# A change to a kernel

A Trainium2 kernel in raw Bass. Each change is traced through the code before it is run; then its result is given, and at the end why.

## The inputs

From the reference program:

~~~python
kernel_name = 'mk_xattn_ffn_d1_seqx_r8_15c625'
~~~

The reference program's inputs, by name, type and shape:

~~~text
x: float32 [64, 128, 128]
ctx_1024: float32 [64, 120, 128]
mask_BxS2_bf0: bool [64, 120]
L0_xattn_wq: float32 [128, 128]
L0_xattn_bq: float32 [128]
L0_xattn_wk: float32 [128, 128]
L0_xattn_bk: float32 [128]
L0_xattn_wv: float32 [128, 128]
L0_xattn_bv: float32 [128]
L0_xattn_wo: float32 [128, 128]
L0_xattn_bo: float32 [128]
L0_ffn_gate_w: float32 [128, 8]
L0_ffn_bias: float32 [8]
L0_ffn_up_w: float32 [8, 128, 512]
L0_ffn_up_b: float32 [8, 512]
L0_ffn_down_w: float32 [8, 512, 128]
L0_ffn_down_b: float32 [8, 128]
L0_ffn_sw_up: float32 [128, 512]
L0_ffn_sb_up: float32 [512]
L0_ffn_sw_down: float32 [512, 128]
L0_ffn_sb_down: float32 [128]
~~~

## The kernel

This version passes the check below. Parts that the changes do not touch are left out, as marked.

~~~python
from contextlib import ExitStack
import numpy as np
import concourse.bass as bass
from concourse import mybir
F32 = mybir.dt.float32
F32R = mybir.dt.float32r
BF16 = mybir.dt.bfloat16
U8 = mybir.dt.uint8
I32 = mybir.dt.int32
ALU = mybir.AluOpType
ACT = mybir.ActivationFunctionType
AX = mybir.AxisListType
NB, LQ, LK, D = 64, 128, 120, 128
NE, FF = 8, 512
GB = 4
NG = NB // GB
T = GB * LQ
TK = GB * LK
BIG = float(2.0 ** 100)
EPS = 1e-5
SCALE = float(1.0 / np.sqrt(8.0))
TOK = NB * LQ
NT = 2 * TOK // T + NE - 1
REGION = TOK + T
XROWS = NE * REGION + (NE - 1) * T
RW = 140
R_W, R_ID = 128, 136
WW = 2064
W_UPL, W_DNH, W_DNL, W_UPB, W_DNB, W_OH = 512, 1024, 1536, 2048, 2052, 2056
PORTIONS = ((0, 4), (4, 8), (8, 12), (12, 14), (14, 16))
PORTION_OF = [p for p, (a, z) in enumerate(PORTIONS) for _ in range(a, z)]
PB = 4 * max(z - a for a, z in PORTIONS)
EARLY = 6
TILES = ([("shared", n) for n in range(EARLY)] + [("routed", r) for r in range(NT)]
         + [("shared", n) for n in range(EARLY, NG)])
R0 = EARLY
LATE0 = EARLY + NT
NX, NP, NR, RG, NWT, NXT, NWS, NYO, NF = 5, 8, 3, 5, 4, 3, 4, 3, 3
C_ID, C_TRIL, C_CAUS, C_ONES, C_PRIO, C_MJ, C_SEL = 0, 128, 256, 384, 512, 520, 524
C_BASE, C_TAU, C_EO, C_REG, C_N = 540, 548, 588, 597, 606
RANK, SCAN = 18, 14
def constants():
    c = np.zeros((128, C_N), np.float32)
    p = np.arange(128)
    c[:, C_ID:C_ID + 128] = np.eye(128)
    c[:, C_TRIL:C_TRIL + 128] = p[:, None] <= p[None, :]
    c[:LK, C_CAUS:C_CAUS + 128] = np.where(p[:LK, None] > p[None, :], -BIG, 0.0)
    c[LK, C_CAUS:C_CAUS + 128] = 1.0
    j = np.arange(4)[:, None]
    c[:, C_ONES:C_ONES + 128] = (np.arange(32)[None, :] // 8 == j).astype(np.float32).reshape(-1)
    c[:, C_PRIO:C_PRIO + 8] = 8.0 - np.arange(8)
    c[:, C_MJ:C_MJ + 4] = (p[:, None] // 8) % 4 == np.arange(4)
    c[:, C_SEL:C_SEL + 16] = (p[:, None] % 32) // 2 == np.arange(16)
    c[:, C_BASE:C_BASE + 8] = REGION * np.arange(8) - 1
    c[:, C_TAU:C_TAU + NT] = np.arange(NT)
    c[:, C_EO:C_EO + 9] = 128 * np.minimum(np.arange(9), 7)
    c[:, C_REG:C_REG + 9] = REGION * np.arange(9)
    return c
def ids():
    p = np.arange(128, dtype=np.int32)[:, None]
    return np.concatenate([p + 128 * np.arange(NB, dtype=np.int32), TOK + 4 * p + np.arange(4, dtype=np.int32)], 1).astype(np.int32)
def stage_order():
    plan = []
    def at(slot, stage, n, i=0):
        time = 7.0 * slot if slot <= 64 else 448 + 4.0 * (slot - 64)
        plan.append((time, len(plan), stage, n, i))
# ... lines 67 to 115 left out
    for ti, (kind, n) in enumerate(TILES):
        def on(k, stage, i=0, ti=ti):
            plan.append((t0 + step * (4 * ti + k), len(plan), stage, ti, i))
# ... lines 119 to 132 left out
        if kind == "routed":
            on(8.8, "yo")
            on(8.9, "add")
        elif ti < R0:
            on(8.8, "yo")
            on(8.9, "acc_w")
        else:
            on(8.8, "finT")
# ... lines 141 to 143 left out
            if 0 <= e < EARLY:
                on(6.0, "f_load", 1)
                on(9.8, "finE")
                on(9.9, "out", 1)
    return [(s, n, i) for _, _, s, n, i in sorted(plan)]
EMPTIES = {"xT": ("xTs", 1), "k": ("k", 1), "q": ("q", 1), "V": ("V", 1), "A": ("A", 4), "nmT": ("R", 1),
           "B": ("B", 4), "PV": ("norm", 1), "wo": ("x1", 1), "x2T": ("x2Ts", 1), "router": ("router", 1),
           "rank": ("place", 1), "up": ("gelu", 1), "down": ("ye", 1), "t_xT": ("t_xs", 1), "yT": ("yo", 1), "bo": ("bo", 1), "vis": ("vis", 1)}
def bank_table(order):
    spare, table = [(i, None) for i in range(8)], {}
    freed_by = {v: k for k, (v, _) in EMPTIES.items()}
    freed_by["finT"] = "yT"
    for stage, n, i in [("vis", 0, 0), ("bo", 0, 0)] + order:
        if stage in EMPTIES and not (stage == "down" and i):
            table[stage, n, i] = [spare.pop(0) for _ in range(EMPTIES[stage][1])]
        if stage in freed_by and not (stage == "R" and i < 3):
            had = (freed_by[stage], n, 0 if stage == "R" else i)
            for g, (b, _) in enumerate(table.get(had, [])):
                spare.append((b, had + (g,)))
    return table
def xattn_moe_kernel(nc, x, ctxT, mask, maskT, wqT, wkT, wvT, woT, bqT, bkT, bvT, bo, gate_w, gbias,
                     up_w, down_w, wtail, sw_up, sb_upT, sw_down, sb_downT, consts, idc, out):
    m_dram = nc.dram_tensor("m_scratch", (NB, LK), BF16, kind="Internal").ap()
    x1_dram = nc.dram_tensor("x1_scratch", (TOK, D), F32, kind="Internal").ap()
    xs_dram = nc.dram_tensor("xs_scratch", (XROWS, RW), F32, kind="Internal").ap()
    acc_dram = nc.dram_tensor("acc_scratch", (TOK + T, D), F32, kind="Internal").ap()
    w_dram = nc.dram_tensor("w_scratch", (NE * 128, WW), F32, kind="Internal").ap()
    order = stage_order()
    bank_of = bank_table(order)
    fins = [(s, n) for s, n, _ in order if s in ("finT", "finE")]
    fin_of = {key: f for f, key in enumerate(fins)}
    def fin_group(f):
        stage, ti = fins[f]
        return TILES[ti][1] if stage == "finT" else ti - LATE0 - 2
    with ExitStack() as ctx:
        def sb(name, shape, dt=F32):
            return ctx.enter_context(nc.sbuf_tensor(name, shape, dt))
        def sem(name):
            return ctx.enter_context(nc.semaphore(name))
        def f(ap):
            return ap.bitcast(F32)
        banks = [ctx.enter_context(nc.psum_tensor(f"bank{i}", [128, 512], F32)) for i in range(8)]
        con = sb("con", [128, C_N])
# ... lines 187 to 190 left out
        idt = sb("idt", [128, NB + 4], I32)
# ... lines 192 to 204 left out
        poison = sb("poison", [128, NB])
        pz = sb("pz", [128, NB])
        pt_ = sb("pt_", [128, 2])
# ... lines 208 to 211 left out
        bqk = sb("bqk", [128, 2])
# ... lines 213 to 234 left out
        R_ = [sb(f"R{i}", [128, 4, 128], F32R) for i in range(NR)]
        rs = sb("rs", [128, 128])
        on = sb("on", [128, 128])
        oc = sb("oc", [128, 1])
        oT_ = [sb(f"oT{i}", [128, 128]) for i in range(2)]
        x2t = sb("x2t", [128, NG, T])
        er = sb("er", [128, NB, NE])
        s1 = sb("s1", [128, PB, NE])
# ... lines 243 to 246 left out
        m1 = sb("m1", [128, PB])
        m2 = sb("m2", [128, PB])
        pm = sb("pm", [128, PB])
        run = sb("run", [128, NE])
# ... lines 251 to 267 left out
        padc = sb("padc", [128, 4, RW])
        zero = x2t[:, 14, :]
# ... lines 270 to 274 left out
        ws_ = [sb(f"ws{i}", [128, 4]) for i in range(NWS)]
        ti_ = [sb(f"ti{i}", [128, 4], I32) for i in range(NWS)]
        am = sb("am", [128, 4])
        ar = sb("ar", [128, 4])
        with ExitStack() as attention:
            def asb(name, shape, dt=F32):
                return attention.enter_context(nc.sbuf_tensor(name, shape, dt))
# ... lines 282 to 288 left out
        def room(name, floats, used):
            if floats > used:
                sb(name, [128, floats - used])
# ... lines 292 to 298 left out
        yo_ = [sb(f"yo{i}", [128, 4, 128]) for i in range(NYO)]
        fa_ = [sb(f"fa{i}", [128, GB, 128]) for i in range(NF)]
        room("room_v", 2 * 16 * 160, (NYO + NF) * T)
        fx_ = [sb(f"fx{i}", [128, GB, 128]) for i in range(NF)]
        room("room_p", NP * 512, NF * T)
        xt_ = [sb(f"xt{i}", [128, 4, RW]) for i in range(NXT)]
        wt_ = [sb("wt0", [128, WW], F32R)]
# ... lines 306 to 310 left out
        d_con, d_small, d_vis, d_km8, d_km, d_mk, d_sh, d_wtl, d_z, d_trash = map(
            sem, ("d_con", "d_small", "d_vis", "d_km8", "d_km", "d_mk", "d_sh", "d_wtl", "d_z", "d_trash"))
# ... lines 313 to 315 left out
        d_stg, d_wst, d_pad, d_add = map(sem, ("d_stg", "d_wst", "d_pad", "d_add"))
        d_accw = [sem(f"d_accw{i}") for i in range(NYO)]
# ... lines 318 to 320 left out
        d_f = [sem(f"d_f{i}") for i in range(NF)]
        d_out = [sem(f"d_out{i}") for i in range(NF)]
        p_set, p_vz, p_rs1, p_rs2, p_xb, p_cut, p_wl, p_lo = map(
            sem, ("p_set", "p_vz", "p_rs1", "p_rs2", "p_xb", "p_cut", "p_wl", "p_lo"))
        v_set, v_id, v_bm, v_bob, v_km, v_vis, v_poi = map(sem, ("v_set", "v_id", "v_bm", "v_bob", "v_km", "v_vis", "v_poi"))
# ... lines 326 to 328 left out
        v_top, v_pos, v_idx, v_bar, v_tab = map(sem, ("v_top", "v_pos", "v_idx", "v_bar", "v_tab"))
        v_xl, v_id2, v_wm, v_ws, v_lo, v_ye, v_yo, v_fa, v_fin = map(
            sem, ("v_xl", "v_id2", "v_wm", "v_ws", "v_lo", "v_ye", "v_yo", "v_fa", "v_fin"))
# ... lines 332 to 337 left out
        SCATTERS = [sum(2 * 4 * (z - a) for p, (a, z) in enumerate(PORTIONS) if p % 2 == par) for par in range(2)]
        block = ctx.enter_context(nc.Block())
        @block.sync
        def _(e):
            def load_x(n):
                e.dma_start(x_[n % NX][:, :, :], x[GB * n:GB * n + GB].rearrange("b q d -> q b d")).then_inc(d_x[n % NX], 16)
            def load_ctx(n):
                e.dma_start(cx_[n % 2][:, :], ctxT[:, TK * n:TK * n + TK]).then_inc(d_cx[n % 2], 16)
# ... lines 346 to 348 left out
            for dst, src in ((wk[:, :], wkT), (wq[:, :], wqT), (wv[:, :], wvT), (wo[:, :], woT), (gw[:, :], gate_w),
                             (gb[:, :], gbias), (bv[:, :], bvT), (bob[:, :], bo.partition_broadcast(128)),
                             (bqk[:, 0:1], bqT), (bqk[:, 1:2], bkT), (idt[:, :], idc)):
                e.dma_start(dst, src).then_inc(d_small, 16)
            e.dma_start(visi[0:LK, :], maskT).then_inc(d_vis, 16)
            e.dma_start(km8[:, :], mask).then_inc(d_km8, 16)
            load_x(1)
# ... lines 356 to 360 left out
            e.dma_start(m_dram, km[:, :]).then_inc(d_km, 16)
            e.wait_ge(d_km, 16)
            e.dma_start(mrow[LK:LK + 1, :, :], m_dram.unsqueeze(0)).then_inc(d_mk, 16)
            e.wait_ge(p_set, 5)
            for n in range(EARLY, NG + 1):
                e.dma_start(acc_dram[T * n:T * n + T].rearrange("(p c) h -> p (c h)", c=4), zero).then_inc(d_z, 16)
            e.wait_ge(v_set, 1)
            for r in range(NE - 1):
                e.dma_start(xs_dram[NE * REGION + T * r:NE * REGION + T * r + T].rearrange("(p c) w -> p c w", c=4),
                            padc[:, :, :]).then_inc(d_trash, 16)
            for stage, n, i in order:
# ... lines 372 to 409 left out
                elif stage == "t_loadw":
# ... lines 411 to 419 left out
                    row = e.value_load(tab[0:1, NT + r:NT + r + 1], min_val=0, max_val=128 * (NE - 1))
                    e.dma_start(f(wt_[r % NWT][:, :]), w_dram[bass.ds(row, 128)]).then_inc(d_wt[r % NWT], 16)
                elif stage == "acc_w":
                    e.wait_ge(v_yo, n + 1)
                    e.dma_start(acc_dram[T * n:T * n + T].rearrange("(b q) d -> q b d", b=GB), yo_[n % NYO][:, :, :]).then_inc(d_accw[n % NYO], 16)
                elif stage == "f_load":
                    ff = fin_of["finE" if i else "finT", n]
                    g = fin_group(ff)
                    if ff == 0:
                        e.wait_ge(d_add, 64 * NT)
                        for q in range(NYO):
                            e.wait_ge(d_accw[q], 16 * ((EARLY - 1 - q) // NYO + 1))
                        for r in range(NX):
                            e.wait_ge(d_x1[r], 16 * ((NG - 1 - r) // NX + 1))
                    if ff >= NF:
                        e.wait_ge(d_out[ff % NF], 16 * (ff // NF))
                        e.wait_ge(v_fin, 7 * (ff - NF + 1))
                    e.dma_start(fa_[ff % NF][:, :, :], acc_dram[T * g:T * g + T].rearrange("(b q) d -> q b d", b=GB)).then_inc(d_f[ff % NF], 16)
                    e.dma_start(fx_[ff % NF][:, :, :], x1_dram[T * g:T * g + T].rearrange("(b q) d -> q b d", b=GB)).then_inc(d_f[ff % NF], 16)
                elif stage == "out":
                    ff = fin_of["finE" if i else "finT", n]
# ... lines 441 to 443 left out
            for r in range(NF):
                e.wait_ge(d_out[r], 16 * ((NG - 1 - r) // NF + 1))
            e.wait_ge(d_z, 16 * (NG + 1 - EARLY))
        @block.scalar
        def _(e):
            e.wait_ge(d_con, 16)
            e.wait_ge(v_bm, 2)
            for stage, n, i in order:
# ... lines 452 to 523 left out
                elif stage == "x2Ts":
                    bk = banks[bank_of["x2T", n, 0][0][0]]
                    e.wait_ge(m_x2T, n + 1)
                    if n == 8:
                        e.wait_ge(d_wst, 16 * NE)
                        e.wait_ge(p_wl, 2 * (NE + 1))
                    if n == 14:
                        e.wait_ge(d_z, 16 * (NG + 1 - EARLY))
                    e.activation(x2t[:, n, :], bk[:, :], ACT.Copy).then_inc(a_x2T, 1)
                elif stage == "router":
                    bk = banks[bank_of["router", n, 0][0][0]]
# ... lines 535 to 569 left out
        def _(e):
            def layer_norm_stats(n, src, stats, agg, var, s_st, s_ag, s_ve, s_rs, s_nb):
                e.wait_ge(s_nb, n)
                for b in range(GB):
                    e.bn_stats(stats[:, b, :], src[:, b, :]).then_inc(s_st, 1)
                e.wait_ge(s_st, 4 * (n + 1))
                for b in range(GB):
                    e.bn_aggr(agg[:, b, :], stats[:, b, :]).then_inc(s_ag, 1)
                e.wait_ge(s_ag, 4 * (n + 1))
                e.wait_ge(s_rs, n)
                e.tensor_scalar(var[:, :], agg[:, :, 1], EPS, None, ALU.add).then_inc(s_ve, 1)
            e.wait_ge(d_small, 176)
            e.wait_ge(p_set, 4)
            e.tensor_copy(padc[:, :, R_ID].bitcast(I32), idt[:, NB:NB + 4]).then_inc(v_set, 1)
            e.wait_ge(d_con, 16)
            e.tensor_copy(causb[:, :], con[:, C_CAUS:C_CAUS + 128]).then_inc(v_id, 1)
            e.tensor_copy(trilb[:, :], con[:, C_TRIL:C_TRIL + 128]).then_inc(v_id, 1)
            for c in range(2):
                e.tensor_scalar(bmj[:, c, :], mj, bqk[:, c:c + 1], None, ALU.mult).then_inc(v_bm, 1)
# ... lines 589 to 599 left out
            e.wait_ge(v_poi, 3)
            e.tensor_scalar(pt_[:, 0:1], pt_[:, 1:2], -1.0, 1.0, ALU.mult, ALU.add).then_inc(v_poi, 1)
            e.tensor_scalar(sc[:, :], pt_[:, 1:2], SCALE, None, ALU.mult).then_inc(v_poi, 1)
            e.tensor_scalar(poison[:, :], pz[:, :], pt_[:, 1:2], 10.0, ALU.mult, ALU.mult).then_inc(v_poi, 1)
            e.wait_ge(v_poi, 6)
            e.tensor_tensor(pz[:, :], poison[:, :], poison[:, :], ALU.subtract).then_inc(v_poi, 1)
            e.tensor_scalar(padb[0:LK, :], visu[0:LK, :], -1e30, pt_[0:LK, 1:2], ALU.mult, ALU.mult).then_inc(v_poi, 1)
            bk = banks[bank_of["bo", 0, 0][0][0]]
            e.wait_ge(m_bo, 1)
            e.tensor_tensor(bob[:, :], bk[:, 0:128], bob[:, :], ALU.add).then_inc(v_bob, 1)
            for stage, n, i in order:
# ... lines 611 to 664 left out
                elif stage == "route":
                    a, z = GB * PORTIONS[n][0], GB * PORTIONS[n][1]
                    N = z - a
                    r0 = RANK * n
                    def bc(v):
                        return v[:, 0:N].unsqueeze(2).to_broadcast([128, N, NE])
                    prio = con[:, C_PRIO:C_PRIO + 8].unsqueeze(1).to_broadcast([128, N, NE])
                    S1, S2, EQ, M = s1[:, 0:N, :], s2[:, 0:N, :], eq[:, 0:N, :], Mb[:, 0:N, :]
                    def first_of(at, src, m, hot):
                        e.wait_ge(v_top, r0 + at)
                        e.tensor_reduce(m[:, 0:N], src, AX.X, ALU.max).then_inc(v_top, 1)
                        e.wait_ge(v_top, r0 + at + 1)
                        e.tensor_tensor(EQ, src, bc(m), ALU.is_equal).then_inc(v_top, 1)
                        e.wait_ge(v_top, r0 + at + 2)
                        e.tensor_tensor(EQ, EQ, prio, ALU.mult).then_inc(v_top, 1)
                        e.wait_ge(v_top, r0 + at + 3)
                        e.tensor_reduce(pm[:, 0:N], EQ, AX.X, ALU.max).then_inc(v_top, 1)
                        e.wait_ge(v_top, r0 + at + 4)
                        e.tensor_tensor(oh[:, hot, 0:N, :], EQ, bc(pm), ALU.is_equal).then_inc(v_top, 1)
                    if i == 0:
# ... lines 685 to 690 left out
                        first_of(2, S1, m1, 0)
# ... lines 692 to 694 left out
                    elif i == 1:
                        first_of(8, S2, m2, 1)
# ... lines 697 to 699 left out
                    else:
# ... lines 701 to 710 left out
                        e.scalar_tensor_tensor(out=rows[:, 0:N, R_W:R_W + 8], in0=S1, scalar=0.1, in1=bc(m2),
                                               op0=ALU.mult, op1=ALU.mult).then_inc(v_top, 1)
                        e.tensor_copy(rows[:, 0:N, R_ID].bitcast(I32), idt[:, a:z]).then_inc(v_idx, 1)
                elif stage == "place":
                    a, z = GB * PORTIONS[n][0], GB * PORTIONS[n][1]
                    N = z - a
# ... lines 717 to 721 left out
                    e.wait_ge(p_set, 8)
# ... lines 723 to 749 left out
                elif stage == "tiles":
                    e.wait_ge(v_pos, SCAN * len(PORTIONS))
                    e.wait_ge(p_set, 11)
                    e.tensor_tensor(cnt[:, :], rowrun[0:1, :], con[0:1, C_BASE:C_BASE + 8], ALU.subtract).then_inc(v_bar, 1)
                    e.tensor_scalar(tab[:, 2 * NT:2 * NT + NE], rowrun[0:1, :], 1.0, None, ALU.add).then_inc(v_tab, 1)
                    e.wait_ge(v_bar, 1)
# ... lines 756 to 795 left out
                elif stage == "t_w":
# ... lines 797 to 800 left out
                    e.tensor_tensor(wtmp[:, :, :], xt_[r % NXT][:, :, R_W:R_W + 8],
                                    f(wt_[r % NWT][:, W_OH:W_OH + 8]).unsqueeze(1).to_broadcast([128, 4, NE]), ALU.mult).then_inc(v_wm, 1)
                    e.wait_ge(v_wm, r + 1)
                    if r >= NWS:
                        e.wait_ge(v_yo, R0 + r - NWS + 1)
                        e.wait_ge(d_add, 64 * (r - NWS + 1))
                    e.tensor_copy(ti_[r % NWS][:, :], xt_[r % NXT][:, :, R_ID].bitcast(I32)).then_inc(v_id2, 1)
                    e.tensor_reduce(ws_[r % NWS][:, :], wtmp[:, :, :], AX.X, ALU.add).then_inc(v_ws, 1)
                elif stage == "lo" and n < LATE0:
                    e.wait_ge(a_hi, k + 1)
# ... lines 811 to 823 left out
                elif stage == "yo":
# ... lines 825 to 827 left out
                    if n == 0:
                        e.wait_ge(m_PV, NB)
                    if NYO <= n < NYO + R0:
                        e.wait_ge(d_accw[n % NYO], 16 * (n // NYO))
                    elif n >= NYO:
                        e.wait_ge(d_add, 64 * (n - NYO - R0 + 1))
                    if kind == "routed":
                        e.wait_ge(v_ws, r + 1)
                        e.tensor_tensor(yo_[n % NYO][:, :, :], bk, ws_[r % NWS][:, :].unsqueeze(2).to_broadcast([128, 4, 128]), ALU.mult).then_inc(v_yo, 1)
                    else:
                        e.tensor_copy(yo_[n % NYO][:, :, :], bk).then_inc(v_yo, 1)
                elif stage in ("finT", "finE"):
                    ff = fin_of[stage, n]
                    fa, fx = fa_[ff % NF][:, :, :], fx_[ff % NF]
                    e.wait_ge(d_f[ff % NF], 32 * (ff // NF + 1))
                    if stage == "finT":
                        e.wait_ge(m_yT, n + 1)
                        bk = banks[bank_of["yT", n, 0][0][0]][:, :].rearrange("p (c h) -> p c h", c=4)
                        e.tensor_tensor(fa, bk, fa, ALU.add).then_inc(v_fa, 1)
                        e.wait_ge(v_fa, n - LATE0 + 1)
                    e.wait_ge(v_fin, 7 * ff)
                    e.tensor_reduce(am[:, :], fa, AX.X, ALU.max, apply_absolute_value=True).then_inc(v_fin, 1)
                    e.wait_ge(v_fin, 7 * ff + 1)
                    e.tensor_scalar(am[:, :], am[:, :], 1e-6, None, ALU.add).then_inc(v_fin, 1)
                    e.wait_ge(v_fin, 7 * ff + 2)
# ... lines 853 to 858 left out
        def _(e):
            e.memset(onesb[:, :], 1.0).then_inc(p_set, 1)
            e.memset(nhalf[:, :], -0.5).then_inc(p_set, 1)
            e.memset(f(onesr[:, :]), 1.0).then_inc(p_set, 1)
            e.memset(padc[:, :, :], 0.0).then_inc(p_set, 1)
            e.memset(zero, 0.0).then_inc(p_set, 1)
            e.memset(one1[:, :], 1.0).then_inc(p_set, 1)
            e.memset(sA[:, 0:16, :], 0.0).then_inc(p_set, 1)
            e.memset(sB[:, 0:16, :], 0.0).then_inc(p_set, 1)
# ... lines 868 to 875 left out
            for stage, n, i in order:
# ... lines 877 to 906 left out
                elif stage == "scatter":
                    rows, idx = x2r_[n % 2], idx_[n % 2]
                    if i == 0:
                        e.wait_ge(v_pos, SCAN * (n + 1))
                        e.wait_ge(v_top, RANK * (n + 1))
                        e.wait_ge(v_idx, n + 1)
                        e.wait_ge(a_xh2, GB * PORTIONS[n][1])
                    for c in range(2):
                        e.indirect_dma_start(xs_dram, bass.IndirectOffsetOnAxis(ap=idx[:, c, i:i + 1], axis=0), rows[:, i, :],
                                             None).then_inc(d_sc[n % 2], 16)
                elif stage == "add":
                    r = TILES[n][1]
                    e.wait_ge(v_yo, n + 1)
                    if r:
                        e.wait_ge(d_add, 64 * r)
                    else:
                        e.wait_ge(d_z, 16 * (NG + 1 - EARLY))
                        for q in range(NYO):
                            e.wait_ge(d_accw[q], 16 * ((EARLY - 1 - q) // NYO + 1))
                    for c in range(4):
                        e.indirect_dma_start(acc_dram, bass.IndirectOffsetOnAxis(ap=ti_[r % NWS][:, c:c + 1], axis=0),
                                             yo_[n % NYO][:, c, :], None, compute_op=ALU.add).then_inc(d_add, 16)
# ... lines 929 to 934 left out
        def _(e):
            def emptied(had):
                if had is None:
                    return
                stage, n, i, g = had
                t = GB * n + i
                if stage == "vis":
                    e.wait_ge(v_poi, 2)
                elif stage == "bo":
                    e.wait_ge(v_bob, 1)
                elif stage == "xT":
                    e.wait_ge(a_xT, n + 1)
                elif stage == "k":
                    e.wait_ge(a_K, 5 * (n + 1))
                elif stage == "q":
                    e.wait_ge(a_Q, 5 * (n + 1))
                elif stage == "V":
                    e.wait_ge(a_V, n + 1)
                elif stage == "A":
                    e.wait_ge(v_mx, 4 * t + g + 1)
                elif stage == "nmT":
                    e.wait_ge(v_R, 4 * (n + 1))
                elif stage == "B":
                    e.wait_ge(a_ex, 4 * t + g + 1)
                elif stage == "PV":
                    e.wait_ge(v_on, t + 1)
                elif stage == "wo":
                    e.wait_ge(v_x1, t + 1)
                elif stage == "x2T":
                    e.wait_ge(a_x2T, n + 1)
                elif stage == "router":
                    e.wait_ge(a_er, n + 1)
                elif stage == "rank":
                    e.wait_ge(v_pos, SCAN * n + 9)
                elif stage == "up":
                    e.wait_ge(a_ge, 4 * n + i + 1)
                elif stage == "down":
                    e.wait_ge(v_ye, n + 1)
                elif stage == "t_xT":
                    e.wait_ge(v_xl, n + 1)
                elif stage == "yT" and n < LATE0:
                    e.wait_ge(v_yo, n + 1)
                elif stage == "yT":
                    e.wait_ge(v_fa, n - LATE0 + 1)
            def take(stage, n, i):
                (b, had), = bank_of[stage, n, i]
                emptied(had)
                return banks[b]
# ... lines 983 to 989 left out
            e.wait_ge(d_small, 176)
            e.matmul(bk[:, 0:128], bv[:, 0:1].to_broadcast([128, 128]), wo[:, :], start=True, stop=True).then_inc(m_bo, 1)
            e.wait_ge(d_con, 16)
            for stage, n, i in order:
# ... lines 994 to 1069 left out
                elif stage == "router":
                    bk = take(stage, n, i)
                    e.wait_ge(a_x2T, n + 1)
                    e.wait_ge(p_set, 6)
# ... lines 1074 to 1078 left out
                elif stage == "rank":
                    bk = take(stage, n, i)
                    N = 8 * GB * (PORTIONS[n][1] - PORTIONS[n][0])
                    M = Mb[:, 0:N // 8, :].rearrange("p b e -> p (b e)")
# ... lines 1083 to 1126 left out
def kernel(**inputs):
    import concourse.bacc as bacc
    from concourse.bass_utils import run_bass_kernel_spmd
    def a(name):
        return np.asarray(inputs[name])
    def c(v):
        return np.ascontiguousarray(v)
    mask = c(a("mask_BxS2_bf0")).view(np.uint8)
    wtail = np.zeros((NE, 128, WW - W_UPB), np.float32)
    wtail[:, :, 0:4] = a("L0_ffn_up_b").reshape(NE, 4, 128).transpose(0, 2, 1)
    wtail[:, :, 4] = a("L0_ffn_down_b")
    wtail[:, :, W_OH - W_UPB:W_OH - W_UPB + NE] = np.eye(NE)[:, None, :]
    arrays = {
# ... lines 1140 to 1161 left out
        "idc": ids(),
# ... lines 1163 to 1165 left out
    for name, v in arrays.items():
        feeds[f"in_{name}"] = v
        args.append(nc.dram_tensor(f"in_{name}", v.shape, mybir.dt.from_np(v.dtype), kind="ExternalInput").ap())
    args.append(nc.dram_tensor("out_0", (NB, LQ, D), F32, kind="ExternalOutput").ap())
# ... lines 1170 to 1173 left out
~~~

## The check

Each version is built for the chip and then run in the instruction-level simulator with its race detector on. The run must end, and the outputs must be finite and agree with the reference within bounds. A version can fail by a data race, a semaphore race, a deadlock, NaN or inf, wrong values, a read of memory that it has not written, or a refusal by the build. The simulator fills memory that was never written with NaN and refuses most reads of bytes that still belong to an earlier tile. The race detector takes semaphore waits and drains, with what follows from them, as order. Queue order serves between TensorE's matmuls and transposes, except in the row-tile case below; on another engine it does not order a compute instruction's write after an earlier compute instruction's read, whatever the distance. It also counts as data races, when nothing orders them, two engines on one PSUM bank and 32-partition quadrant, reads included; two matmuls from different row tiles of one tiling mode into one bank and quadrant; and two Pool instructions in which different Q7 cores both read or both write the same 16 partitions, the cores being counted from each operand's start partition. A wait on an engine's compute instruction covers its earlier compute instructions. Most reads of SBUF or PSUM bytes last written under another tensor's name are refused, padding included.

## Change 1, to the kernel above

~~~diff
--- before.py
+++ after.py
@@ -24,9 +24,9 @@
 REGION = TOK + T
 XROWS = NE * REGION + (NE - 1) * T
 RW = 140
-R_W, R_ID = 128, 136
+R_W, R_F, R_ID, R_PAD = 128, 136, 137, 138
 WW = 2064
-W_UPL, W_DNH, W_DNL, W_UPB, W_DNB, W_OH = 512, 1024, 1536, 2048, 2052, 2056
+W_UPL, W_DNH, W_DNL, W_UPB, W_DNB, W_F, W_OH = 512, 1024, 1536, 2048, 2052, 2053, 2056
 PORTIONS = ((0, 4), (4, 8), (8, 12), (12, 14), (14, 16))
 PORTION_OF = [p for p, (a, z) in enumerate(PORTIONS) for _ in range(a, z)]
 PB = 4 * max(z - a for a, z in PORTIONS)
@@ -37,7 +37,7 @@
 LATE0 = EARLY + NT
 NX, NP, NR, RG, NWT, NXT, NWS, NYO, NF = 5, 8, 3, 5, 4, 3, 4, 3, 3
 C_ID, C_TRIL, C_CAUS, C_ONES, C_PRIO, C_MJ, C_SEL = 0, 128, 256, 384, 512, 520, 524
-C_BASE, C_TAU, C_EO, C_REG, C_N = 540, 548, 588, 597, 606
+C_BASE, C_TAU, C_EO, C_REG, C_TOK, C_PAD, C_N = 540, 548, 588, 597, 606, 670, 674
 RANK, SCAN = 18, 14
 def constants():
     c = np.zeros((128, C_N), np.float32)
@@ -55,10 +55,9 @@
     c[:, C_TAU:C_TAU + NT] = np.arange(NT)
     c[:, C_EO:C_EO + 9] = 128 * np.minimum(np.arange(9), 7)
     c[:, C_REG:C_REG + 9] = REGION * np.arange(9)
+    c[:, C_TOK:C_TOK + NB] = p[:, None] + LQ * np.arange(NB)
+    c[:, C_PAD:C_PAD + 4] = TOK + 4 * p[:, None] + np.arange(4)
     return c
-def ids():
-    p = np.arange(128, dtype=np.int32)[:, None]
-    return np.concatenate([p + 128 * np.arange(NB, dtype=np.int32), TOK + 4 * p + np.arange(4, dtype=np.int32)], 1).astype(np.int32)
 def stage_order():
     plan = []
     def at(slot, stage, n, i=0):
@@ -132,17 +131,18 @@
         on(8.7, "yT")
         if kind == "routed":
             on(8.8, "yo")
-            on(8.9, "add")
+            on(8.9, "send")
         elif ti < R0:
             on(8.8, "yo")
-            on(8.9, "acc_w")
         else:
+            on(8.0, "fsum")
             on(8.8, "finT")
             on(8.9, "out")
             on(5.0, "f_load")
             e = ti - LATE0 - 2
             if 0 <= e < EARLY:
                 on(6.0, "f_load", 1)
+                on(9.5, "fsum", 1)
                 on(9.8, "finE")
                 on(9.9, "out", 1)
     return [(s, n, i) for _, _, s, n, i in sorted(plan)]
@@ -162,11 +162,11 @@
                 spare.append((b, had + (g,)))
     return table
 def xattn_moe_kernel(nc, x, ctxT, mask, maskT, wqT, wkT, wvT, woT, bqT, bkT, bvT, bo, gate_w, gbias,
-                     up_w, down_w, wtail, sw_up, sb_upT, sw_down, sb_downT, consts, idc, out):
+                     up_w, down_w, wtail, sw_up, sb_upT, sw_down, sb_downT, consts, out):
     m_dram = nc.dram_tensor("m_scratch", (NB, LK), BF16, kind="Internal").ap()
     x1_dram = nc.dram_tensor("x1_scratch", (TOK, D), F32, kind="Internal").ap()
     xs_dram = nc.dram_tensor("xs_scratch", (XROWS, RW), F32, kind="Internal").ap()
-    acc_dram = nc.dram_tensor("acc_scratch", (TOK + T, D), F32, kind="Internal").ap()
+    y_dram = nc.dram_tensor("y_scratch", (2 * TOK + NT * T, D), F32, kind="Internal").ap()
     w_dram = nc.dram_tensor("w_scratch", (NE * 128, WW), F32, kind="Internal").ap()
     order = stage_order()
     bank_of = bank_table(order)
@@ -188,7 +188,6 @@
         ones32 = con[:, C_ONES:C_ONES + 128].rearrange("p (j m) -> p j m", j=4)
         mj = con[:, C_MJ:C_MJ + 4]
         sel = con[:, C_SEL:C_SEL + 16].rearrange("p (b j) -> p b j", b=4)
-        idt = sb("idt", [128, NB + 4], I32)
         trilb = sb("trilb", [128, 128], BF16)
         onesb = sb("onesb", [128, 128], BF16)
         causb = sb("causb", [128, 128], BF16)
@@ -202,7 +201,6 @@
         visi = sb("visi", [128, NB // 4], I32)
         visu = visi[:, :].bitcast(U8)
         padb = sb("padb", [128, NB])
-        poison = sb("poison", [128, NB])
         pz = sb("pz", [128, NB])
         pt_ = sb("pt_", [128, 2])
         wq = sb("wq", [128, 128])
@@ -239,6 +237,7 @@
         oT_ = [sb(f"oT{i}", [128, 128]) for i in range(2)]
         x2t = sb("x2t", [128, NG, T])
         er = sb("er", [128, NB, NE])
+        poison = er[:, 0:8, :].rearrange("p b e -> p (b e)")
         s1 = sb("s1", [128, PB, NE])
         s2 = sb("s2", [128, PB, NE])
         eq = sb("eq", [128, PB, NE])
@@ -247,6 +246,7 @@
         m1 = sb("m1", [128, PB])
         m2 = sb("m2", [128, PB])
         pm = sb("pm", [128, PB])
+        pm1 = sb("pm1", [128, PB])
         run = sb("run", [128, NE])
         rowrun = sb("rowrun", [128, NE])
         sA = sb("sA", [128, 16 + PB, NE])
@@ -266,7 +266,6 @@
         rowf = sb("rowf", [1, NT])
         tab = sb("tab", [1, 2 * NT + NE], I32)
         padc = sb("padc", [128, 4, RW])
-        zero = x2t[:, 14, :]
         wsh = sb("wsh", [128, W_UPB], F32R)
         shb = sb("shb", [128, 8])
         stg_ = [x2t[:, 12, :], x2t[:, 13, :]]
@@ -274,6 +273,8 @@
         wtmp = sb("wtmp", [128, 4, NE])
         ws_ = [sb(f"ws{i}", [128, 4]) for i in range(NWS)]
         ti_ = [sb(f"ti{i}", [128, 4], I32) for i in range(NWS)]
+        second = sb("second", [128, 4])
+        place = sb("place", [128, 4])
         am = sb("am", [128, 4])
         ar = sb("ar", [128, 4])
         with ExitStack() as attention:
@@ -298,9 +299,11 @@
         gl_ = [sb(f"gl{i}", [128, T], F32R) for i in range(RG)]
         yo_ = [sb(f"yo{i}", [128, 4, 128]) for i in range(NYO)]
         fa_ = [sb(f"fa{i}", [128, GB, 128]) for i in range(NF)]
-        room("room_v", 2 * 16 * 160, (NYO + NF) * T)
+        es_ = [sb(f"es{i}", [128, GB, 128]) for i in range(4)]
         fx_ = [sb(f"fx{i}", [128, GB, 128]) for i in range(NF)]
-        room("room_p", NP * 512, NF * T)
+        fb_ = [sb(f"fb{i}", [128, GB, 128]) for i in range(NF)]
+        es_ += [sb(f"es{i}", [128, GB, 128]) for i in range(4, EARLY)]
+        room("room_p", NP * 512, (2 * NF + EARLY - 4) * T)
         xt_ = [sb(f"xt{i}", [128, 4, RW]) for i in range(NXT)]
         wt_ = [sb("wt0", [128, WW], F32R)]
         room("room_m", NB * LK // 2, NXT * 4 * RW + WW)
@@ -308,20 +311,20 @@
             wt_.append(sb(f"wt{1 + i}", [128, WW], F32R))
             room(f"room_r{i}", PB * RW, WW)
         wt_.append(sb("wt3", [128, WW], F32R))
-        d_con, d_small, d_vis, d_km8, d_km, d_mk, d_sh, d_wtl, d_z, d_trash = map(
-            sem, ("d_con", "d_small", "d_vis", "d_km8", "d_km", "d_mk", "d_sh", "d_wtl", "d_z", "d_trash"))
+        d_con, d_small, d_vis, d_km8, d_km, d_mk, d_sh, d_wtl, d_trash = map(
+            sem, ("d_con", "d_small", "d_vis", "d_km8", "d_km", "d_mk", "d_sh", "d_wtl", "d_trash"))
         d_x = [sem(f"d_x{i}") for i in range(NX)]
         d_cx = [sem(f"d_cx{i}") for i in range(2)]
         d_x1 = [sem(f"d_x1_{i}") for i in range(NX)]
-        d_stg, d_wst, d_pad, d_add = map(sem, ("d_stg", "d_wst", "d_pad", "d_add"))
-        d_accw = [sem(f"d_accw{i}") for i in range(NYO)]
+        d_stg, d_wst, d_pad = map(sem, ("d_stg", "d_wst", "d_pad"))
+        d_y = [sem(f"d_y{i}") for i in range(NYO)]
         d_sc = [sem(f"d_sc{i}") for i in range(2)]
         d_t = [sem(f"d_t{i}") for i in range(NXT)]
         d_wt = [sem(f"d_wt{i}") for i in range(NWT)]
         d_f = [sem(f"d_f{i}") for i in range(NF)]
         d_out = [sem(f"d_out{i}") for i in range(NF)]
-        p_set, p_vz, p_rs1, p_rs2, p_xb, p_cut, p_wl, p_lo = map(
-            sem, ("p_set", "p_vz", "p_rs1", "p_rs2", "p_xb", "p_cut", "p_wl", "p_lo"))
+        p_set, p_vz, p_rs1, p_rs2, p_xb, p_cut, p_wl, p_lo, p_fs = map(
+            sem, ("p_set", "p_vz", "p_rs1", "p_rs2", "p_xb", "p_cut", "p_wl", "p_lo", "p_fs"))
         v_set, v_id, v_bm, v_bob, v_km, v_vis, v_poi = map(sem, ("v_set", "v_id", "v_bm", "v_bob", "v_km", "v_vis", "v_poi"))
         v_st1, v_ag1, v_ve1, v_nb1, v_st2, v_ag2, v_ve2, v_nb2 = map(
             sem, ("v_st1", "v_ag1", "v_ve1", "v_nb1", "v_st2", "v_ag2", "v_ve2", "v_nb2"))
@@ -348,7 +351,7 @@
             load_ctx(0)
             for dst, src in ((wk[:, :], wkT), (wq[:, :], wqT), (wv[:, :], wvT), (wo[:, :], woT), (gw[:, :], gate_w),
                              (gb[:, :], gbias), (bv[:, :], bvT), (bob[:, :], bo.partition_broadcast(128)),
-                             (bqk[:, 0:1], bqT), (bqk[:, 1:2], bkT), (idt[:, :], idc)):
+                             (bqk[:, 0:1], bqT), (bqk[:, 1:2], bkT)):
                 e.dma_start(dst, src).then_inc(d_small, 16)
             e.dma_start(visi[0:LK, :], maskT).then_inc(d_vis, 16)
             e.dma_start(km8[:, :], mask).then_inc(d_km8, 16)
@@ -361,9 +364,6 @@
             e.dma_start(m_dram, km[:, :]).then_inc(d_km, 16)
             e.wait_ge(d_km, 16)
             e.dma_start(mrow[LK:LK + 1, :, :], m_dram.unsqueeze(0)).then_inc(d_mk, 16)
-            e.wait_ge(p_set, 5)
-            for n in range(EARLY, NG + 1):
-                e.dma_start(acc_dram[T * n:T * n + T].rearrange("(p c) h -> p (c h)", c=4), zero).then_inc(d_z, 16)
             e.wait_ge(v_set, 1)
             for r in range(NE - 1):
                 e.dma_start(xs_dram[NE * REGION + T * r:NE * REGION + T * r + T].rearrange("(p c) w -> p c w", c=4),
@@ -419,22 +419,20 @@
                         e.wait_ge(v_ye, n - NWT + 1)
                     row = e.value_load(tab[0:1, NT + r:NT + r + 1], min_val=0, max_val=128 * (NE - 1))
                     e.dma_start(f(wt_[r % NWT][:, :]), w_dram[bass.ds(row, 128)]).then_inc(d_wt[r % NWT], 16)
-                elif stage == "acc_w":
-                    e.wait_ge(v_yo, n + 1)
-                    e.dma_start(acc_dram[T * n:T * n + T].rearrange("(b q) d -> q b d", b=GB), yo_[n % NYO][:, :, :]).then_inc(d_accw[n % NYO], 16)
                 elif stage == "f_load":
                     ff = fin_of["finE" if i else "finT", n]
                     g = fin_group(ff)
                     if ff == 0:
-                        e.wait_ge(d_add, 64 * NT)
                         for q in range(NYO):
-                            e.wait_ge(d_accw[q], 16 * ((EARLY - 1 - q) // NYO + 1))
+                            e.wait_ge(d_y[q], 64 * ((NT - 1 - q) // NYO + 1))
                         for r in range(NX):
                             e.wait_ge(d_x1[r], 16 * ((NG - 1 - r) // NX + 1))
                     if ff >= NF:
                         e.wait_ge(d_out[ff % NF], 16 * (ff // NF))
                         e.wait_ge(v_fin, 7 * (ff - NF + 1))
-                    e.dma_start(fa_[ff % NF][:, :, :], acc_dram[T * g:T * g + T].rearrange("(b q) d -> q b d", b=GB)).then_inc(d_f[ff % NF], 16)
+                    for c, dst in enumerate((fa_, fb_)):
+                        e.dma_start(dst[ff % NF][:, :, :], y_dram[TOK * c + T * g:TOK * c + T * g + T]
+                                    .rearrange("(b q) d -> q b d", b=GB)).then_inc(d_f[ff % NF], 16)
                     e.dma_start(fx_[ff % NF][:, :, :], x1_dram[T * g:T * g + T].rearrange("(b q) d -> q b d", b=GB)).then_inc(d_f[ff % NF], 16)
                 elif stage == "out":
                     ff = fin_of["finE" if i else "finT", n]
@@ -443,7 +441,6 @@
                     e.dma_start(out[GB * g:GB * g + GB].rearrange("b q d -> q b d"), fx_[ff % NF][:, :, :]).then_inc(d_out[ff % NF], 16)
             for r in range(NF):
                 e.wait_ge(d_out[r], 16 * ((NG - 1 - r) // NF + 1))
-            e.wait_ge(d_z, 16 * (NG + 1 - EARLY))
         @block.scalar
         def _(e):
             e.wait_ge(d_con, 16)
@@ -527,8 +524,6 @@
                     if n == 8:
                         e.wait_ge(d_wst, 16 * NE)
                         e.wait_ge(p_wl, 2 * (NE + 1))
-                    if n == 14:
-                        e.wait_ge(d_z, 16 * (NG + 1 - EARLY))
                     e.activation(x2t[:, n, :], bk[:, :], ACT.Copy).then_inc(a_x2T, 1)
                 elif stage == "router":
                     bk = banks[bank_of["router", n, 0][0][0]]
@@ -578,10 +573,10 @@
                 e.wait_ge(s_ag, 4 * (n + 1))
                 e.wait_ge(s_rs, n)
                 e.tensor_scalar(var[:, :], agg[:, :, 1], EPS, None, ALU.add).then_inc(s_ve, 1)
-            e.wait_ge(d_small, 176)
-            e.wait_ge(p_set, 4)
-            e.tensor_copy(padc[:, :, R_ID].bitcast(I32), idt[:, NB:NB + 4]).then_inc(v_set, 1)
+            e.wait_ge(d_small, 160)
+            e.wait_ge(p_set, 6)
             e.wait_ge(d_con, 16)
+            e.tensor_copy(padc[:, :, R_ID], con[:, C_PAD:C_PAD + 4]).then_inc(v_set, 1)
             e.tensor_copy(causb[:, :], con[:, C_CAUS:C_CAUS + 128]).then_inc(v_id, 1)
             e.tensor_copy(trilb[:, :], con[:, C_TRIL:C_TRIL + 128]).then_inc(v_id, 1)
             for c in range(2):
@@ -600,9 +595,9 @@
             e.wait_ge(v_poi, 3)
             e.tensor_scalar(pt_[:, 0:1], pt_[:, 1:2], -1.0, 1.0, ALU.mult, ALU.add).then_inc(v_poi, 1)
             e.tensor_scalar(sc[:, :], pt_[:, 1:2], SCALE, None, ALU.mult).then_inc(v_poi, 1)
-            e.tensor_scalar(poison[:, :], pz[:, :], pt_[:, 1:2], 10.0, ALU.mult, ALU.mult).then_inc(v_poi, 1)
+            e.tensor_scalar(poison, pz[:, :], pt_[:, 1:2], 10.0, ALU.mult, ALU.mult).then_inc(v_poi, 1)
             e.wait_ge(v_poi, 6)
-            e.tensor_tensor(pz[:, :], poison[:, :], poison[:, :], ALU.subtract).then_inc(v_poi, 1)
+            e.tensor_tensor(pz[:, :], poison, poison, ALU.subtract).then_inc(v_poi, 1)
             e.tensor_scalar(padb[0:LK, :], visu[0:LK, :], -1e30, pt_[0:LK, 1:2], ALU.mult, ALU.mult).then_inc(v_poi, 1)
             bk = banks[bank_of["bo", 0, 0][0][0]]
             e.wait_ge(m_bo, 1)
@@ -670,7 +665,7 @@
                         return v[:, 0:N].unsqueeze(2).to_broadcast([128, N, NE])
                     prio = con[:, C_PRIO:C_PRIO + 8].unsqueeze(1).to_broadcast([128, N, NE])
                     S1, S2, EQ, M = s1[:, 0:N, :], s2[:, 0:N, :], eq[:, 0:N, :], Mb[:, 0:N, :]
-                    def first_of(at, src, m, hot):
+                    def first_of(at, src, m, pm, hot):
                         e.wait_ge(v_top, r0 + at)
                         e.tensor_reduce(m[:, 0:N], src, AX.X, ALU.max).then_inc(v_top, 1)
                         e.wait_ge(v_top, r0 + at + 1)
@@ -688,12 +683,12 @@
                         e.wait_ge(v_top, r0 + 1)
                         e.reciprocal(S1, S2).then_inc(v_top, 1)
                         e.wait_ge(v_pos, SCAN * n)
-                        first_of(2, S1, m1, 0)
+                        first_of(2, S1, m1, pm1, 0)
                         e.wait_ge(v_top, r0 + 7)
                         e.scalar_tensor_tensor(out=S2, in0=oh[:, 0, 0:N, :], scalar=-4.0, in1=S1, op0=ALU.mult,
                                                op1=ALU.add).then_inc(v_top, 1)
                     elif i == 1:
-                        first_of(8, S2, m2, 1)
+                        first_of(8, S2, m2, pm, 1)
                         e.wait_ge(v_top, r0 + 13)
                         e.wait_ge(m_rk, n)
                         e.tensor_tensor(M, oh[:, 0, 0:N, :], oh[:, 1, 0:N, :], ALU.add).then_inc(v_top, 1)
@@ -710,7 +705,8 @@
                         rows = x2r_[n % 2]
                         e.scalar_tensor_tensor(out=rows[:, 0:N, R_W:R_W + 8], in0=S1, scalar=0.1, in1=bc(m2),
                                                op0=ALU.mult, op1=ALU.mult).then_inc(v_top, 1)
-                        e.tensor_copy(rows[:, 0:N, R_ID].bitcast(I32), idt[:, a:z]).then_inc(v_idx, 1)
+                        e.tensor_copy(rows[:, 0:N, R_F], pm1[:, 0:N]).then_inc(v_idx, 1)
+                        e.tensor_copy(rows[:, 0:N, R_ID], con[:, C_TOK + a:C_TOK + z]).then_inc(v_idx, 1)
                 elif stage == "place":
                     a, z = GB * PORTIONS[n][0], GB * PORTIONS[n][1]
                     N = z - a
@@ -719,7 +715,7 @@
                     ranks = bk[:, 0:8 * N].rearrange("p (b e) -> p b e", e=8)
                     total = bk[:, 128:128 + 8 * N].rearrange("p (b e) -> p b e", e=8)
                     e.wait_ge(m_rk, n + 1)
-                    e.wait_ge(p_set, 8)
+                    e.wait_ge(p_set, 9)
                     if n == 0:
                         e.tensor_copy(run[:, :], con[:, C_BASE:C_BASE + 8]).then_inc(v_pos, 1)
                     else:
@@ -749,7 +745,7 @@
                     e.tensor_copy(idx_[n % 2][:, :, 0:N], posf[:, :, 0:N]).then_inc(v_pos, 1)
                 elif stage == "tiles":
                     e.wait_ge(v_pos, SCAN * len(PORTIONS))
-                    e.wait_ge(p_set, 11)
+                    e.wait_ge(p_set, 13)
                     e.tensor_tensor(cnt[:, :], rowrun[0:1, :], con[0:1, C_BASE:C_BASE + 8], ALU.subtract).then_inc(v_bar, 1)
                     e.tensor_scalar(tab[:, 2 * NT:2 * NT + NE], rowrun[0:1, :], 1.0, None, ALU.add).then_inc(v_tab, 1)
                     e.wait_ge(v_bar, 1)
@@ -800,11 +796,15 @@
                     e.wait_ge(v_ws, r)
                     e.tensor_tensor(wtmp[:, :, :], xt_[r % NXT][:, :, R_W:R_W + 8],
                                     f(wt_[r % NWT][:, W_OH:W_OH + 8]).unsqueeze(1).to_broadcast([128, 4, NE]), ALU.mult).then_inc(v_wm, 1)
-                    e.wait_ge(v_wm, r + 1)
+                    e.tensor_scalar(second[:, :], xt_[r % NXT][:, :, R_F], f(wt_[r % NWT][:, W_F:W_F + 1]), float(TOK),
+                                    ALU.not_equal, ALU.mult).then_inc(v_wm, 1)
+                    e.scalar_tensor_tensor(out=place[:, :], in0=xt_[r % NXT][:, :, R_PAD], scalar=float(T * r), in1=xt_[r % NXT][:, :, R_ID],
+                                           op0=ALU.mult, op1=ALU.add).then_inc(v_wm, 1)
+                    e.wait_ge(v_wm, 3 * (r + 1))
                     if r >= NWS:
                         e.wait_ge(v_yo, R0 + r - NWS + 1)
-                        e.wait_ge(d_add, 64 * (r - NWS + 1))
-                    e.tensor_copy(ti_[r % NWS][:, :], xt_[r % NXT][:, :, R_ID].bitcast(I32)).then_inc(v_id2, 1)
+                        e.wait_ge(d_y[(r - NWS) % NYO], 64 * ((r - NWS) // NYO + 1))
+                    e.tensor_tensor(ti_[r % NWS][:, :], place[:, :], second[:, :], ALU.add).then_inc(v_id2, 1)
                     e.tensor_reduce(ws_[r % NWS][:, :], wtmp[:, :, :], AX.X, ALU.add).then_inc(v_ws, 1)
                 elif stage == "lo" and n < LATE0:
                     e.wait_ge(a_hi, k + 1)
@@ -827,26 +827,27 @@
                     e.wait_ge(m_yT, n + 1)
                     if n == 0:
                         e.wait_ge(m_PV, NB)
-                    if NYO <= n < NYO + R0:
-                        e.wait_ge(d_accw[n % NYO], 16 * (n // NYO))
-                    elif n >= NYO:
-                        e.wait_ge(d_add, 64 * (n - NYO - R0 + 1))
                     if kind == "routed":
+                        if r >= NYO:
+                            e.wait_ge(d_y[r % NYO], 64 * (r // NYO))
                         e.wait_ge(v_ws, r + 1)
-                        e.tensor_tensor(yo_[n % NYO][:, :, :], bk, ws_[r % NWS][:, :].unsqueeze(2).to_broadcast([128, 4, 128]), ALU.mult).then_inc(v_yo, 1)
+                        e.tensor_tensor(yo_[r % NYO][:, :, :], bk, ws_[r % NWS][:, :].unsqueeze(2).to_broadcast([128, 4, 128]), ALU.mult).then_inc(v_yo, 1)
                     else:
-                        e.tensor_copy(yo_[n % NYO][:, :, :], bk).then_inc(v_yo, 1)
+                        e.tensor_copy(es_[r][:, :, :], bk).then_inc(v_yo, 1)
                 elif stage in ("finT", "finE"):
                     ff = fin_of[stage, n]
-                    fa, fx = fa_[ff % NF][:, :, :], fx_[ff % NF]
-                    e.wait_ge(d_f[ff % NF], 32 * (ff // NF + 1))
+                    fa, fx = fa_[ff % NF], fx_[ff % NF]
+                    e.wait_ge(p_fs, ff + 1)
+                    e.wait_ge(d_f[ff % NF], 48 * (ff // NF + 1))
                     if stage == "finT":
                         e.wait_ge(m_yT, n + 1)
-                        bk = banks[bank_of["yT", n, 0][0][0]][:, :].rearrange("p (c h) -> p c h", c=4)
-                        e.tensor_tensor(fa, bk, fa, ALU.add).then_inc(v_fa, 1)
-                        e.wait_ge(v_fa, n - LATE0 + 1)
+                        own = banks[bank_of["yT", n, 0][0][0]][:, :].rearrange("p (c h) -> p c h", c=4)
+                    else:
+                        own = es_[fin_group(ff)][:, :, :]
+                    e.tensor_tensor(fa[:, :, :], own, fa[:, :, :], ALU.add).then_inc(v_fa, 1)
+                    e.wait_ge(v_fa, ff + 1)
                     e.wait_ge(v_fin, 7 * ff)
-                    e.tensor_reduce(am[:, :], fa, AX.X, ALU.max, apply_absolute_value=True).then_inc(v_fin, 1)
+                    e.tensor_reduce(am[:, :], fa[:, :, :], AX.X, ALU.max, apply_absolute_value=True).then_inc(v_fin, 1)
                     e.wait_ge(v_fin, 7 * ff + 1)
                     e.tensor_scalar(am[:, :], am[:, :], 1e-6, None, ALU.add).then_inc(v_fin, 1)
                     e.wait_ge(v_fin, 7 * ff + 2)
@@ -861,7 +862,9 @@
             e.memset(nhalf[:, :], -0.5).then_inc(p_set, 1)
             e.memset(f(onesr[:, :]), 1.0).then_inc(p_set, 1)
             e.memset(padc[:, :, :], 0.0).then_inc(p_set, 1)
-            e.memset(zero, 0.0).then_inc(p_set, 1)
+            e.wait_ge(p_set, 4)
+            e.memset(padc[:, :, R_F:R_F + 1], -1.0).then_inc(p_set, 1)
+            e.memset(padc[:, :, R_PAD:R_PAD + 1], 1.0).then_inc(p_set, 1)
             e.memset(one1[:, :], 1.0).then_inc(p_set, 1)
             e.memset(sA[:, 0:16, :], 0.0).then_inc(p_set, 1)
             e.memset(sB[:, 0:16, :], 0.0).then_inc(p_set, 1)
@@ -909,23 +912,22 @@
                     if i == 0:
                         e.wait_ge(v_pos, SCAN * (n + 1))
                         e.wait_ge(v_top, RANK * (n + 1))
-                        e.wait_ge(v_idx, n + 1)
+                        e.wait_ge(v_idx, 2 * (n + 1))
                         e.wait_ge(a_xh2, GB * PORTIONS[n][1])
                     for c in range(2):
                         e.indirect_dma_start(xs_dram, bass.IndirectOffsetOnAxis(ap=idx[:, c, i:i + 1], axis=0), rows[:, i, :],
                                              None).then_inc(d_sc[n % 2], 16)
-                elif stage == "add":
+                elif stage == "send":
                     r = TILES[n][1]
                     e.wait_ge(v_yo, n + 1)
-                    if r:
-                        e.wait_ge(d_add, 64 * r)
-                    else:
-                        e.wait_ge(d_z, 16 * (NG + 1 - EARLY))
-                        for q in range(NYO):
-                            e.wait_ge(d_accw[q], 16 * ((EARLY - 1 - q) // NYO + 1))
+                    e.wait_ge(v_id2, r + 1)
                     for c in range(4):
-                        e.indirect_dma_start(acc_dram, bass.IndirectOffsetOnAxis(ap=ti_[r % NWS][:, c:c + 1], axis=0),
-                                             yo_[n % NYO][:, c, :], None, compute_op=ALU.add).then_inc(d_add, 16)
+                        e.indirect_dma_start(y_dram, bass.IndirectOffsetOnAxis(ap=ti_[r % NWS][:, c:c + 1], axis=0),
+                                             yo_[r % NYO][:, c, :], None).then_inc(d_y[r % NYO], 16)
+                elif stage == "fsum":
+                    ff = fin_of["finE" if i else "finT", n]
+                    e.wait_ge(d_f[ff % NF], 48 * (ff // NF + 1))
+                    e.tensor_tensor(fa_[ff % NF][:, :, :], fa_[ff % NF][:, :, :], fb_[ff % NF][:, :, :], ALU.add).then_inc(p_fs, 1)
                 elif stage == "lo" and n >= LATE0:
                     e.wait_ge(a_hi, k + 1)
                     if k >= RG:
@@ -975,7 +977,7 @@
                 elif stage == "yT" and n < LATE0:
                     e.wait_ge(v_yo, n + 1)
                 elif stage == "yT":
-                    e.wait_ge(v_fa, n - LATE0 + 1)
+                    e.wait_ge(v_fa, fin_of["finT", n] + 1)
             def take(stage, n, i):
                 (b, had), = bank_of[stage, n, i]
                 emptied(had)
@@ -987,7 +989,7 @@
             e.matmul(bk[:, 0:64], trilb[0:LK, :], vis[0:LK, :], start=True, stop=True)
             e.matmul(bk[:, 64:128], onesb[0:LK, :], vis[0:LK, :], start=True, stop=True, skip_group_check=True).then_inc(m_vis, 1)
             bk = take("bo", 0, 0)
-            e.wait_ge(d_small, 176)
+            e.wait_ge(d_small, 160)
             e.matmul(bk[:, 0:128], bv[:, 0:1].to_broadcast([128, 128]), wo[:, :], start=True, stop=True).then_inc(m_bo, 1)
             e.wait_ge(d_con, 16)
             for stage, n, i in order:
@@ -1070,7 +1072,7 @@
                 elif stage == "router":
                     bk = take(stage, n, i)
                     e.wait_ge(a_x2T, n + 1)
-                    e.wait_ge(p_set, 6)
+                    e.wait_ge(p_set, 7)
                     for b in range(GB):
                         e.matmul(bk[:, 8 * b:8 * b + 8], x2t[:, n, 128 * b:128 * b + 128], gw[:, :], start=True, stop=False,
                                  skip_group_check=True)
@@ -1135,6 +1137,7 @@
     wtail = np.zeros((NE, 128, WW - W_UPB), np.float32)
     wtail[:, :, 0:4] = a("L0_ffn_up_b").reshape(NE, 4, 128).transpose(0, 2, 1)
     wtail[:, :, 4] = a("L0_ffn_down_b")
+    wtail[:, :, W_F - W_UPB] = 8.0 - np.arange(NE)[:, None]
     wtail[:, :, W_OH - W_UPB:W_OH - W_UPB + NE] = np.eye(NE)[:, None, :]
     arrays = {
         "x": c(a("x")),
@@ -1159,7 +1162,6 @@
         "sw_down": c(a("L0_ffn_sw_down").reshape(4, 128, D).transpose(1, 0, 2).reshape(128, FF)),
         "sb_downT": c(a("L0_ffn_sb_down").reshape(128, 1)),
         "consts": constants(),
-        "idc": ids(),
     }
     nc = bacc.Bacc("TRN2", target_bir_lowering=False, num_devices=1)
     feeds, args = {}, []
~~~

### Trace

1. Hunks in order.
- Constants: `R_ID` 136→137, new `R_F`=136, `R_PAD`=138, `W_F`=2053, `C_TOK`, `C_PAD`; `ids()`, `idc` and `idt` go.
- Stage order: `add`→`send`, `acc_w` dropped, `fsum` added.
- DRAM: `acc_dram`→`y_dram` of 2*TOK+NT*T rows.
- SBUF: `poison` becomes a view of `er`; `zero` goes; new `pm1`, `second`, `place`, `es_`, `fb_`.
- Semaphores: `d_z`, `d_add`, `d_accw` out; `d_y[3]`, `p_fs` in.
- Sync: `d_small` has 10 loads, zero fill removed, `f_load` has three DMAs.
- ACT: the `d_z` wait goes.
- DVE: `padc` ids, `first_of` with `pm`, two `v_idx` increments, p_set waits 8→9 and 11→13, `t_w`, `yo`, fin stages.
- Pool: one memset out, two in, `send`, `fsum`.
- PE: `d_small` 160, `v_fa` by fin index, p_set 6→7.
- Host: `wtail` column 5.

2. Row layout and index arithmetic. `NT` = 2*8192/512+7 = 39. A real row has `R_F` = `pm1` = 8-e of the first expert; `W_F` holds 8-e of the tile's expert. `second` is 0 or 8192, so the two picks of a token land in the two halves of `y_dram`. A pad row has R_F=-1, R_PAD=1 and id 8192+4p+c, so it lands at 16384+512r+4p+c. The last, r=38, ends at 16384+19456+511, inside 16384+39*512. Within a send no index repeats. All values are below 2^24, so fp32 carries them exactly. Real rows need `R_PAD` = 0; the write of those `x2r_` tail columns is left out, and no verdict rests on it.

3. Space of the reused areas. Area v: 2*16*160 = 5120 floats; yo 3, fa 3, es0–3 make 10*512 = 5120. Area p: 8*512 = 4096; fx 3, fb 3, es4–5 make 8*512. Both fill exactly. `es_` is first written under that name by DVE after `e.wait_ge(m_PV, NB)` at n=0, which covers PE's reads of the old data; `fb_` is written by `f_load` first.

4. Can `poison` in `er` be clobbered early? DVE reads it into `pz` in setup. The ACT write of `er` follows the router matmul, which follows x2T and so later DVE work on the same queue; that wait covers the earlier read. No other use of `poison` is printed.

5. `pm1` across portions: `first_of(2, S1, m1, pm1, 0)` of portion n writes after `e.wait_ge(v_pos, SCAN * n)`, whose place instructions come later on DVE than the `R_F` copy of portion n-1. The read is covered. `v_idx` reaches 2(n+1), as the scatter waits.

6. `t_w`: three v_wm increments, wait 3(r+1): 3 at r=0, 60 at r=19, 117 at r=38. `second` and `place` are rewritten after `e.wait_ge(v_ws, r)`, and the reduce that raises it follows the read by `ti_`. `ti_` slot reuse at r=4 waits `d_y[0]`≥64, which is send 0 in full.

7. `send` and `yo`. r=0,1,2 need no wait; r=3 waits d_y[0]≥64; r=38 waits d_y[2]≥64*12=768. Send r on a slot is issued only after the earlier send there has landed, so increments of two sends on one semaphore never mix. The Trainium skill's DMA page requires the full count for landed data, and each 64 is four times 16. The end value at `f_load` 0 is 64*13=832 for each q, matching 13 sends.

8. `fsum` and fin. Times per tile: load 5.0/6.0, fsum 8.0/9.5, fin 8.8/9.8. Pool's order of fsums equals the order of `fins`. `d_f` rises 48 per use. `f_load` ff waits v_fin of ff-3, which follows p_fs of ff-3, so fa and fb are free. The last send, at 4*LATE0+4.9, precedes `f_load` 0 at 4*LATE0+5 and fsum at +8, so Pool does not block its own sends. DVE's `own` is the single PSUM operand; Pool touches only SBUF. The `yT` release uses `fin_of["finT", n] + 1`, matching the count that now includes finE.

9. `d_small`: 10 loads give 160, and both printed waits read 160. `padc`: the second and third memsets follow `wait_ge(p_set, 4)`, and the DVE id copy follows p_set 6. These close.

10. p_set, counted by hand. Old printed order: onesb 1, nhalf 2, onesr 3, padc 4, zero 5, one1 6, sA 7, sB 8. New: onesb 1, nhalf 2, onesr 3, padc 4, R_F 5, R_PAD 6, one1 7, sA 8, sB 9. Router 6→7 names one1 in both; place 8→9 names sB in both. Every later memset thus shifts by exactly one.

11. Does the tiles wait shift by one? It goes `e.wait_ge(p_set, 11)` → `e.wait_ge(p_set, 13)`, a shift of two. After sB the old code needs three more increments to reach 11. The line offsets of the hunks before and after (+3 both) show that nothing was inserted in the left-out Pool lines between. The same three give 9+3 = 12. Thirteen is reached only if the left-out lines hold a fourth increment that no printed wait of the old code named. No printed wait asked for more than 11, the natural total.

12. Consequence at 12: DVE stops at `tiles` before `cnt` and `tab`. Sync's `t_loadw` reads `tab`, Pool and PE then wait on DVE, and nobody raises p_set further. The run cannot end. This would hold on every schedule.

13. Weighing. Index ranges, `d_y` slots, fin buffers and overlays close on printed waits. The one count that does not follow is p_set 13 against a reachable 12; the remaining doubt is the partly left-out memset list. The forecast is that DVE hangs at the tiles stage.

Verdict before the run: it deadlocks (chance of passing: 36 in 100).

### Result

The version passed the check.

## Why change 1 passed

A near version failed with a data race:

~~~text
RaceCondition: Single-core race (core 0)
WRITE(y_scratch) without proper synchronization with prior op WRITE(y_scratch) that updates d_y0 to 720, but this WRITE only waited on d_y0 >= 704. Both are SDMA packets (numbered per (queue, engine) ring, over the whole run, in the order their producers registered them): prior is packet #260 on SWDGE queue 0 (qPoolDynamic) engine 4; current is packet #264 on SWDGE queue 0 (qPoolDynamic) engine 0: different SDMA engines of one queue, and nothing but a waited semaphore orders packets across engines. Remedy: wait the earlier DMA's semaphore before issuing the later one, or keep every packet of o [cut]
[cut]
~~~

From that version to this one (the hunks that bear on the fault; 4 others are left out):

~~~diff
--- before.py
+++ after.py
@@ -25,5 +25,5 @@
 XROWS = NE * REGION + (NE - 1) * T
 RW = 140
-R_W, R_F, R_ID = 128, 136, 137
+R_W, R_F, R_ID, R_PAD = 128, 136, 137, 138
 WW = 2064
 W_UPL, W_DNH, W_DNL, W_UPB, W_DNB, W_F, W_OH = 512, 1024, 1536, 2048, 2052, 2053, 2056
@@ -167,5 +167,5 @@
     x1_dram = nc.dram_tensor("x1_scratch", (TOK, D), F32, kind="Internal").ap()
     xs_dram = nc.dram_tensor("xs_scratch", (XROWS, RW), F32, kind="Internal").ap()
-    y_dram = nc.dram_tensor("y_scratch", (2 * TOK + T, D), F32, kind="Internal").ap()
+    y_dram = nc.dram_tensor("y_scratch", (2 * TOK + NT * T, D), F32, kind="Internal").ap()
     w_dram = nc.dram_tensor("w_scratch", (NE * 128, WW), F32, kind="Internal").ap()
     order = stage_order()
@@ -275,4 +275,5 @@
         ti_ = [sb(f"ti{i}", [128, 4], I32) for i in range(NWS)]
         second = sb("second", [128, 4])
+        place = sb("place", [128, 4])
         am = sb("am", [128, 4])
         ar = sb("ar", [128, 4])
@@ -798,9 +799,11 @@
                     e.tensor_scalar(second[:, :], xt_[r % NXT][:, :, R_F], f(wt_[r % NWT][:, W_F:W_F + 1]), float(TOK),
                                     ALU.not_equal, ALU.mult).then_inc(v_wm, 1)
-                    e.wait_ge(v_wm, 2 * (r + 1))
+                    e.scalar_tensor_tensor(out=place[:, :], in0=xt_[r % NXT][:, :, R_PAD], scalar=float(T * r), in1=xt_[r % NXT][:, :, R_ID],
+                                           op0=ALU.mult, op1=ALU.add).then_inc(v_wm, 1)
+                    e.wait_ge(v_wm, 3 * (r + 1))
                     if r >= NWS:
                         e.wait_ge(v_yo, R0 + r - NWS + 1)
                         e.wait_ge(d_y[(r - NWS) % NYO], 64 * ((r - NWS) // NYO + 1))
-                    e.tensor_tensor(ti_[r % NWS][:, :], xt_[r % NXT][:, :, R_ID], second[:, :], ALU.add).then_inc(v_id2, 1)
+                    e.tensor_tensor(ti_[r % NWS][:, :], place[:, :], second[:, :], ALU.add).then_inc(v_id2, 1)
                     e.tensor_reduce(ws_[r % NWS][:, :], wtmp[:, :, :], AX.X, ALU.add).then_inc(v_ws, 1)
                 elif stage == "lo" and n < LATE0:
@@ -862,4 +865,5 @@
             e.wait_ge(p_set, 4)
             e.memset(padc[:, :, R_F:R_F + 1], -1.0).then_inc(p_set, 1)
+            e.memset(padc[:, :, R_PAD:R_PAD + 1], 1.0).then_inc(p_set, 1)
             e.memset(one1[:, :], 1.0).then_inc(p_set, 1)
             e.memset(sA[:, 0:16, :], 0.0).then_inc(p_set, 1)
~~~

The riskiest place is the padding rows of the scattered output. The old kernel serialised its sends with `e.wait_ge(d_add, 64 * r)`. The new `send` waits only for v_yo and v_id2, and `yo` for the slot's `d_y`, so up to three sends can be in flight.

Real rows do not collide, because the `second` offset puts a token's two picks in different halves. Pad rows carry 8192+4p+c, moved by 8192 through R_F = -1. In the near version every tile's pads therefore shared the T rows after 2*TOK. Its message fits: 720 is the first of the four increments of send 33, and 704 = 64*11 is what `yo` 33 waited for. The later write is likely the same column of send 34, since within one send the pad rows 4p+c are distinct.

The passing version adds `scalar=float(T * r)` times R_PAD, set to 1.0 in `padc`, and sizes `y_dram` as 2*TOK + NT*T. Tile r's pads then own rows 16384+512r to 16384+512r+511. The rule comes from the message and the Trainium skill's DMA page: for these sends, with no drain between them, only a waited completion semaphore orders the DMA writes across engines. Disjoint rows need no such order.

On a chip. No chip run of this version is shown, and a pass in the simulator leaves that open.

The trace in hindsight. Steps 11 to 13 went wrong; the printed counts of step 10 and its shift by one hold, and step 13 only repeats the false "reachable 12" of step 11. Step 11 called 11 "the natural total" because no printed wait of the old code asked for more. A `wait_ge` gives a floor, not the count of increments, and the list of setup memsets is printed only in part. The pass shows that p_set reaches at least 13, so the unchanged lines hold at least four increments after the one for `sB`. The jump from 11 to 13 was therefore no evidence of a hang, and step 12's "on every schedule" did not follow. The printed mark of left-out lines directly after the `sB` memset showed that the total could not be formed.

Step 2 had the decisive formula, 16384+512r+4p+c, but checked repeats only "Within a send". Step 7 checked semaphore increments, not overlap of the DRAM rows. Neither said that dropping `e.wait_ge(d_add, 64 * r)` leaves several sends in flight and that `T * r` makes their pad rows disjoint. The other recounted numbers hold.

To carry over. When a change lets indirect DMA sends overlap that a semaphore used to serialise, compute the destination rows, padding included, across sends as well as within one. Do not take the largest printed wait on a semaphore for its final count.
